# A change to a kernel

A Trainium2 kernel in raw Bass. Each change is traced through the code before it is run; then its result is given, and at the end why.

## The inputs

The reference program's inputs, by name, type and shape:

~~~text
x: float32 [16, 128, 256]
ctx_768: float32 [16, 128, 192]
mask_BxS_bk0: bool [16, 128]
g_xattn: float32 [1]
g_ffn: float32 [1]
L0_xattn_Wq: float32 [256, 256]
L0_xattn_Wkv: float32 [512, 192]
L0_ffn_w_router: float32 [256, 8]
L0_ffn_fc1_w: float32 [8, 256, 512]
L0_ffn_fc2_w: float32 [8, 256, 256]
L0_ffn_gate_w: float32 [256, 512]
L0_ffn_up_w: float32 [256, 512]
L0_ffn_down_w: float32 [512, 256]
~~~

## The kernel

This version passes the check below. Parts that the changes do not touch are left out, as marked.

~~~python
from contextlib import ExitStack
import numpy as np
import concourse.bass as bass
from concourse import mybir
ALU = mybir.AluOpType
ACT = mybir.ActivationFunctionType
F32 = mybir.dt.float32
F32R = mybir.dt.float32r
BF16 = mybir.dt.bfloat16
I32 = mybir.dt.int32
U32 = mybir.dt.uint32
U8 = mybir.dt.uint8
AX_X = mybir.AxisListType.X
P = 128
HEADS = 16
HD = 16
PIECES = 6
VW = HD + 1
NV = 96
Q_SLOTS = [(0, 0), (1, 1), (2, 2), (3, 0), (4, 1), (5, 0)]
K_SLOTS = [(0, 0), (1, 0), (2, 0), (3, 1), (4, 1), (5, 2)]
TURN = 8
CLAMPED = "the tables are clamped to this range on the chip"
HEAD = 5
EPS = 1e-5
TWO_ONES = float(np.array([0x3F803F80], np.uint32).view(np.float32)[0])
class Group:
    def __init__(self, i, c):
        self.i, self.c = i, c
        self.par = c % 2
    def n(self, k, d=0, plus=0):
        const = k * (self.c + d) + plus
        return const if isinstance(self.i, int) else self.i * (2 * k) + const
    def turns(self, k, d=0):
        const = k * ((self.c + d) // 2 + 1)
        return const if isinstance(self.i, int) else self.i * k + const
class Tile:
    def __init__(self, i, c):
        self.i, self.c = i, c
    def n(self, plus=0):
        return self.c + plus if isinstance(self.i, int) else self.i * TURN + (self.c + plus)
    def laps(self, d, more=0):
        const = 16 * ((self.c + d) // 4 + more)
        return const if isinstance(self.i, int) else self.i * (4 * TURN) + const
    def since(self, first):
        return not isinstance(self.i, int) or self.c >= first
def build_program(nc, x, ctx_t, mask, gates, wq, wk, wv, w_router, fc1, fc2, gate_w, up_w, down_w, out):
    T, D = x.shape
    B = T // P
    G = B // 2
    TG = 2 * P
    KC = ctx_t.shape[0]
    E = w_router.shape[2]
    FI = fc1.shape[2] // 2
    ISH = gate_w.shape[2]
    R = T + P
    NULL_ROW = E * R
    NT = (2 * T + E * (P - 1)) // P
    ROW = D + 2
    CH = 4
    NCH = B // CH
    NJ = ISH // P
    xs = nc.dram_tensor("dispatched", (NULL_ROW + P, ROW), F32, kind="Internal").ap()
    ys = nc.dram_tensor("expert_rows", (2 * T, D), F32, kind="Internal").ap()
    x_view = x.rearrange("(b p) d -> p b d", p=P)
    out_view = out.rearrange("(b p) d -> p b d", p=P)
    y_view = ys.rearrange("(k b p) d -> p k b d", k=2, p=P)
    with ExitStack() as es:
        start = {}
        def sb(name, shape, dt=F32):
            start[name] = nc.sbuf_base
            return es.enter_context(nc.sbuf_tensor(name, shape, dt))
        def over(name, place, shape, words=0):
            return nc.alloc_sbuf_tensor_at(name, shape, F32R, offset=start[place] + 4 * words)
        def sem(name):
            return es.enter_context(nc.semaphore(name))
        wq_s = sb("wq_s", [P, 2, 2, P])
        wk_s = sb("wk_s", [KC, 2, 2, P])
        wv_s = sb("wv_s", [KC, 2, D])
        wr_s = sb("wr_s", [P, 2, NV])
        fc1_s = sb("fc1_s", [P, 2 * E, 2 * FI])
        fc2_s = sb("fc2_s", [P, 2 * E, D])
        gate_s = sb("gate_s", [P, 2, ISH])
        up_s = sb("up_s", [P, 2, ISH])
        down_s = sb("down_s", [P, NJ, D])
        x_all = sb("x_all", [P, B, D])
        xt_all = sb("xt_all", [P, 2, T])
# ... lines 88 to 90 left out
        xn_t = work[:, 2 * D:4 * D].rearrange("p (k t) -> p k t", k=2)
        q_rest = work[:, 4 * D:6 * D]
        k_rest = work[:, 6 * D:8 * D]
        q_pc = work[:, 8 * D:11 * D].bitcast(BF16).rearrange("p (s t) -> p s t", s=3)
        k_pc = work[:, 11 * D:14 * D].bitcast(BF16).rearrange("p (s t) -> p s t", s=3)
        stacks = sb("stacks", [P, 2, 2, HEADS, TG], BF16)
        q_st, k_st = stacks[:, 0], stacks[:, 1]
        v_s = sb("v_s", [P, 2, 2, VW * (HEADS - 1) + NV + 1])
        probs = sb("probs", [P, 4, 8, P])
        row_s = sb("row_s", [P, 2, 4, ROW])
        xt_grp = sb("xt_grp", [P, 2, TG])
        att = sb("att", [P, D])
        hid_0 = sb("hid_0", [P, NJ, CH * P])
        sig_0 = sb("sig_0", [P, 2, CH * P])
        ident = sb("ident", [P, P])
        ident_b = sb("ident_b", [P, P], BF16)
        before = sb("before", [P, P], BF16)
        ones_b = sb("ones_b", [P, P], BF16)
        ones_r = sb("ones_r", [1, P])
        mask_u = sb("mask_u", [P, B // 4], U32)
        mask_f = sb("mask_f", [P, B])
# ... lines 112 to 150 left out
        t_f = sb("t_f", [1, NT])
        tri_f = sb("tri_f", [1, 8, 8])
        c_f = sb("c_f", [1, 8])
        c_up = sb("c_up", [1, 8], I32)
        c_sh = sb("c_sh", [1, 8], I32)
        nt_f = sb("nt_f", [1, 8])
        end_m = sb("end_m", [1, 8, 8])
        end_f = sb("end_f", [1, 8])
        jump = sb("jump", [1, 8])
        past = sb("past", [1, NT, 8])
        past_j = sb("past_j", [1, NT, 8])
        eid_f = sb("eid_f", [1, NT])
        base_f = sb("base_f", [1, NT])
        base_g = sb("base_g", [1, NT])
        eid_i = sb("eid_i", [1, NT], I32)
        base_i = sb("base_i", [1, NT], I32)
        pad_f = sb("pad_f", [1, 8])
        pad_i = sb("pad_i", [1, 8], I32)
        zrow = sb("zrow", [P, ROW])
        wt = sb("wt", [P, 4])
        st_f = stacks[:, :, :, :, :].rearrange("p s a h t -> p (s a h t)").bitcast(F32)
        q_f, k_f = st_f[:, 0:8192 // 2], st_f[:, 8192 // 2:8192]
        fc1_hi, fc1_lo = over("fc1_hi", "stacks", [P, 2 * E, 2 * FI]), over("fc1_lo", "fc1_s", [P, 2 * E, 2 * FI])
        gate_hi, gate_lo = over("gate_hi", "work", [P, 2, ISH]), over("gate_lo", "gate_s", [P, 2, ISH])
        up_hi, up_lo = over("up_hi", "work", [P, 2, ISH], 2 * ISH), over("up_lo", "up_s", [P, 2, ISH])
        down_hi, down_lo = over("down_hi", "work", [P, NJ, D], 4 * ISH), over("down_lo", "down_s", [P, NJ, D])
        xt_hi = over("xt_hi", "hid_0", [P, 4, CH * P])
        xt_lo = over("xt_lo", "xt_all", [P, 2, T])
        hid_hi = over("hid_hi", "stacks", [P, NJ, CH * P], 4096)
        hid_lo = over("hid_lo", "stacks", [P, NJ, CH * P], 4096 + NJ * CH * P)
        sil_sh = sig_0[:, :, :]
        y_in = [q_f[:, 0:8 * D].rearrange("p (k t d) -> p k t d", k=2, t=CH),
                q_f[:, 8 * D:16 * D].rearrange("p (k t d) -> p k t d", k=2, t=CH)]
        pf = probs[:, :, :, :].rearrange("p a h t -> p (a h t)")
        xs_in = pf[:, 0:4 * ROW].rearrange("p (r c) -> p r c", r=4)
        hid_1 = pf[:, 2048:4096].rearrange("p (j t) -> p j t", j=NJ)
        o0 = 4 * ROW
        xs_hi = over("xs_hi", "probs", [P, 2, 2, P], o0)
        xs_lo = over("xs_lo", "sig_0", [P, 2, 2, P])
        o0 += 4 * P
        sil = pf[:, o0:o0 + 2 * FI].rearrange("p (r c) -> p r c", r=2)
        o0 += 2 * FI
        act = pf[:, o0:o0 + 2 * FI].rearrange("p (r c) -> p r c", r=2)
        o0 += 2 * FI
        act_t = pf[:, o0:o0 + 4 * P].rearrange("p (r k t) -> p r k t", r=2, k=2)
        y_out = v_s[:, :, :, :].rearrange("p a b c -> p (a b c)")[:, 0:4 * D].rearrange("p (r c) -> p r c", r=4)
        dst_u = slot_u[:, 0, :]
        ps = es.enter_context(nc.psum_tensor("ps", [P, 8, 512], F32))
        ps_s = ps[:, 0:2, :].rearrange("p b (h t) -> p (b h) t", h=4)
        ps_t = ps[:, 2:4, :].rearrange("p b (h t) -> p (b h) t", h=4)
        ps_o = ps[:, 4, :]
        ps_a = ps[:, 5, :].rearrange("p (k t) -> p k t", k=2)
        ps_b = ps[:, 6, :].rearrange("p (c t) -> p c t", c=2)
        ps_c = ps[:, 7, :]
# ... lines 205 to 208 left out
        names = """x_in0 x_in1 x_rest ctx_in0 ctx_in1 wq_in wk_in wv_in kones_ok small_in wr_in ffn_in fc1_in fc2_in
            const_ok tanh_ok gates_done zero_row_ok v_ones_ok wr_ok mask_ok
            ln1_var rs1_ok rm1_ok xn_ok xnt_done xnt_ok q_done k_done v_done q1_ok q2_ok q3_ok k1_ok k2_ok k3_ok
            qr_ok kr_ok qst0 qst1 kst0 kst1 v_ok s_done max_ok pieces_ok maxt_done maxt_ok rows_in0 rows_in1
            st_done probs_ok pv_done o_read ln2_var rs2_ok xn2_ok dup_ok x2t_done xt_ok xt_out router_done lg_read
            dif_ok ex_ok oh_ok cum_ok pos_done pos_read slots_ok scat0 scat1 table_ok pad_out
            dve_link pool_link act_link
            gu_done sil_ok hid_ok down_done base_ok
            tile_in0 tile_in1 tile_in2 tile_in3 xst_done xst_ok h_done silm_ok act_ok actt_done actt_ok y_done y_ok
            dst_ok ysc0 ysc1 ysc2 ysc3 y_in0 y_in1 y_added sig_ok out_done
            fhi_ok flo_ok high_ok low_ok xlo_ok prod_ok hhi_ok""".split()
        S = {n: sem(n) for n in names}
        x_in0, x_in1, x_rest = S["x_in0"], S["x_in1"], S["x_rest"]
        wq_in, wk_in, wv_in, kones_ok = S["wq_in"], S["wk_in"], S["wv_in"], S["kones_ok"]
        small_in, wr_in, ffn_in, fc1_in, fc2_in = S["small_in"], S["wr_in"], S["ffn_in"], S["fc1_in"], S["fc2_in"]
        ctx_in = [S["ctx_in0"], S["ctx_in1"]]
        const_ok, tanh_ok, gates_done, zero_row_ok = S["const_ok"], S["tanh_ok"], S["gates_done"], S["zero_row_ok"]
        v_ones_ok, wr_ok, mask_ok, ln1_var, rs1_ok, rm1_ok = (S["v_ones_ok"], S["wr_ok"], S["mask_ok"], S["ln1_var"],
                                                              S["rs1_ok"], S["rm1_ok"])
        xn_ok, xnt_done, xnt_ok, q_done, k_done, v_done = (S["xn_ok"], S["xnt_done"], S["xnt_ok"], S["q_done"],
# ... lines 229 to 237 left out
        x2t_done, xt_ok, xt_out, router_done, lg_read = (S["x2t_done"], S["xt_ok"], S["xt_out"], S["router_done"],
                                                         S["lg_read"])
        dif_ok, ex_ok, oh_ok, pos_done, pos_read, slots_ok = (S["dif_ok"], S["ex_ok"], S["oh_ok"], S["pos_done"],
                                                              S["pos_read"], S["slots_ok"])
        scat = [S["scat0"], S["scat1"]]
        cum_ok = S["cum_ok"]
        table_ok, pad_out = S["table_ok"], S["pad_out"]
        dve_link, pool_link = S["dve_link"], S["pool_link"]
        gu_done, sil_ok, hid_ok, down_done, base_ok = (S["gu_done"], S["sil_ok"], S["hid_ok"], S["down_done"],
                                                       S["base_ok"])
        tile_in = [S[f"tile_in{r}"] for r in range(4)]
        ysc = [S[f"ysc{r}"] for r in range(4)]
        y_got = [S["y_in0"], S["y_in1"]]
        xst_done, xst_ok, h_done, silm_ok, act_ok = (S["xst_done"], S["xst_ok"], S["h_done"], S["silm_ok"],
                                                     S["act_ok"])
        actt_done, actt_ok, y_done, y_ok, dst_ok = (S["actt_done"], S["actt_ok"], S["y_done"], S["y_ok"],
                                                    S["dst_ok"])
        fhi_ok, flo_ok, high_ok, low_ok = S["fhi_ok"], S["flo_ok"], S["high_ok"], S["low_ok"]
        xlo_ok, prod_ok, hhi_ok = S["xlo_ok"], S["prod_ok"], S["hhi_ok"]
        y_added, sig_ok, out_done = S["y_added"], S["sig_ok"], S["out_done"]
        def held(eng, value):
            return value if isinstance(value, int) else eng.to_reg(value)
        def attention_steps(eng, body):
            def step(i, c):
                body(Group(i, c), now=0 <= c < G, soon=-1 <= c < G - 1, later=c < G - 2, past=c >= 1)
            step(0, -2)
            step(0, -1)
            step(0, 0)
            with eng.Fori(0, (G - 4) // 2) as i:
                step(i, 1)
                step(i, 2)
            for c in range(G - 3, G + 1):
                step(0, c)
        def expert_steps(eng, body, load=None):
            def run(i, c, n):
                values = load(i, c, n) if load else None
                for r in range(n):
                    body(Tile(i, c + r), *([values[r]] if load else []))
            turns = (NT - HEAD) // TURN
            run(0, 0, HEAD)
            with eng.Fori(0, turns) as i:
                run(i, HEAD, TURN)
            run(0, HEAD + TURN * turns, NT - HEAD - TURN * turns)
        block = es.enter_context(nc.Block())
        @block.sync
        def _(sp):
            sp.dma_start(x_all[:, 0:2, :], x_view[:, 0:2, :]).then_inc(x_in0, 16)
            sp.sem_inc(xt_out, 16)
            def load_k(g, par, count):
                if g.c >= 1:
                    old = held(sp, g.n(4))
                    sp.wait_ge(small_in, 32)
                    sp.wait_ge(st_done, old)
                for piece, ready in ((0, k1_ok), (1, k2_ok), (2, k3_ok)):
                    sp.wait_ge(ready, count)
                    for s, p in K_SLOTS:
                        if p == piece:
                            sp.dma_start(k_st[HD * s:HD * s + HD, par].rearrange("p h t -> p (h t)"),
                                         k_pc[:, p, :]).then_inc(kst[par], 16)
            def body(g, now, soon, later, past):
                pn = 1 - g.par
                if later:
# ... lines 300 to 315 left out
                if past:
                    sp.wait_ge(xt_ok, g.n(1))
                    off = g.n(TG, -1)
                    dst = xt_all[:, :, off:off + TG] if isinstance(off, int) else xt_all[:, :, bass.ds(off, TG)]
                    sp.dma_start(dst, xt_grp[:, :, :]).then_inc(xt_out, 16)
                if soon:
                    e2 = g.n(2, 1)
                    part = slice(e2, e2 + 2) if isinstance(e2, int) else bass.ds(e2, 2)
                    sp.dma_start(fc1_s[:, part, :], fc1[:, part, :]).then_inc(fc1_in, 16)
                    sp.dma_start(fc2_s[:, part, :], fc2[:, part, :]).then_inc(fc2_in, 16)
                if later:
                    if now:
# ... lines 328 to 343 left out
            sp.wait_ge(zero_row_ok, 1)
            sp.wait_ge(table_ok, 1)
            pads = nc.values_load_multi_w_load_instructions(
                pad_i[0:1, :], engines=[mybir.EngineType.SP], min_val=0, max_val=NULL_ROW - P)[1]
            for e in range(E):
                sp.dma_start(xs[bass.ds(pads[e], P), :], zrow[:, :]).then_inc(pad_out, 16)
            first = nc.values_load_multi_w_load_instructions(
                base_i[0:1, 0:HEAD], engines=[mybir.EngineType.SP], min_val=0, max_val=NULL_ROW, skip_runtime_bounds_check_because=CLAMPED)[1]
            sp.wait_ge(scat[0], 64 * (G // 2))
            sp.wait_ge(scat[1], 64 * (G // 2) + 16)
            sp.wait_ge(pad_out, 16 * E)
            def first_rows(i, c, n):
                at = base_i[0:1, c:c + n] if isinstance(i, int) else base_i[0:1, bass.ds(i * TURN + c, n)]
                return nc.values_load_multi_w_load_instructions(
                    at, engines=[mybir.EngineType.SP], min_val=0, max_val=NULL_ROW, skip_runtime_bounds_check_because=CLAMPED)[1]
            def load_tile(t, row):
                r = t.c % 4
                if t.since(4):
                    sp.wait_ge(xst_done, t.n(-3))
                    sp.wait_ge(dst_ok, t.n(-3))
                sp.dma_start(xs_in[:, r, :], xs[bass.ds(row, P), :]).then_inc(tile_in[r], 16)
# ... lines 365 to 407 left out
            def low_of_fc1(e):
                w = fc1_s[:, 2 * e:2 * e + 2, :]
                pool.wait_ge(fhi_ok, e + 1)
                nc.gpsimd.tensor_tensor(fc1_lo[:, 2 * e:2 * e + 2, :], w, fc1_hi[:, 2 * e:2 * e + 2, :].bitcast(F32),
                                        ALU.subtract).then_inc(flo_ok, 1)
            def third_of_k(g, count):
                pool.wait_ge(k2_ok, count)
                if g.c >= 0:
                    pool.wait_ge(kst[g.par], g.turns(96))
                nc.gpsimd.tensor_tensor(k_pc[:, 2, :], k_rest[:, :], k_pc[:, 1, :], ALU.subtract).then_inc(k3_ok, 1)
# ... lines 418 to 457 left out
            def low_half(low, w, high):
                nc.gpsimd.tensor_tensor(low, w, high.bitcast(F32), ALU.subtract).then_inc(low_ok, 1)
# ... lines 460 to 481 left out
        def _(sa):
            sa.dma_start(wk_s[:, :, :, :], wk).then_inc(wk_in, 16)
            sa.dma_start(wq_s[:, :, :, :], wq).then_inc(wq_in, 16)
            def first_of_k(g, count, bank):
                sa.wait_ge(k_done, count)
                if g.c >= 0:
                    sa.wait_ge(kst[g.par], g.turns(96))
                nc.scalar.activation(k_pc[:, 0, :], ps[:, bank, :], ACT.Copy).then_inc(k1_ok, 1)
            def second_of_k(count):
                sa.wait_ge(kr_ok, count)
                nc.scalar.activation(k_pc[:, 1, :], k_rest[:, :], ACT.Copy).then_inc(k2_ok, 1)
            def high_of_fc1(e):
                sa.wait_ge(fc1_in, 16 * E)
                nc.scalar.activation(fc1_hi[:, 2 * e:2 * e + 2, :], fc1_s[:, 2 * e:2 * e + 2, :],
                                     ACT.Copy).then_inc(fhi_ok, 1)
            def gate_tanh(j):
                sa.wait_ge(gu_done, j + 1)
                if j >= 2:
                    sa.wait_ge(hid_ok, j - 1)
                nc.scalar.activation(sig_0[:, j % 2], ps[:, 5, :], ACT.Tanh, scale=0.5).then_inc(sig_ok, 1)
            def body(g, now, soon, later, past):
                pn = 1 - g.par
                def exp(j, h):
                    sa.wait_ge(st_done, g.n(4, 0, 2 * j + h + 1))
                    if not (isinstance(g.i, int) and g.c == 0):
                        sa.wait_ge(pv_done, g.n(4, -1, 2 * j + h + 1))
                    nc.scalar.activation(probs[:, 2 * j + h], ps_t, ACT.Exp, scale=HD ** -0.5).then_inc(probs_ok, 1)
                def max_rows(j, d):
                    par = (g.par + d) % 2
# ... lines 511 to 515 left out
                    sa.wait_ge(maxt_done, count)
                    nc.scalar.activation(mx_t[:, j, :], ps_m, ACT.Copy).then_inc(maxt_ok, 1)
                    sa.wait_ge(small_in, 32)
                    sa.wait_ge(maxt_ok, count)
# ... lines 520 to 526 left out
                if soon:
# ... lines 528 to 533 left out
                    nc.scalar.activation(dst, ps[:, 5, :].rearrange("p (j h e) -> p j h e", j=2, h=HEADS),
                                         ACT.Copy).then_inc(v_ok, 1)
                if past:
                    sa.wait_ge(x2t_done, g.n(1))
                    sa.wait_ge(xt_out, g.n(16))
                    nc.scalar.activation(xt_grp[:, :, :], ps_x, ACT.Copy).then_inc(xt_ok, 1)
                if now:
                    exp(0, 0)
                if g.c >= 0 and soon:
                    second_of_k(g.n(1, 2))
                if past:
                    sa.wait_ge(xn2_ok, g.n(2))
                    nc.scalar.activation(row_s[:, pn, 3, 0:D], row_s[:, pn, 2, 0:D], ACT.Copy).then_inc(dup_ok, 1)
                if now:
                    exp(0, 1)
# ... lines 549 to 555 left out
                if later:
                    sa.wait_ge(xnt_done, g.n(1, 3))
                    if g.c >= -1:
                        sa.wait_ge(q_done, g.n(1, 2))
                    nc.scalar.activation(xn_t[:, :, :], ps_b, ACT.Copy).then_inc(xnt_ok, 1)
                if now:
                    exp(1, 0)
                    sa.wait_ge(xn2_ok, g.n(2, 0, 1))
                    nc.scalar.activation(row_s[:, g.par, 1, 0:D], row_s[:, g.par, 0, 0:D],
                                         ACT.Copy).then_inc(dup_ok, 1)
                if later:
                    sa.wait_ge(q_done, g.n(1, 3))
                    if g.c >= -1:
                        sa.wait_ge(qst[pn], g.turns(96, 1))
                    nc.scalar.activation(q_pc[:, 0, :], ps[:, 6, :], ACT.Copy).then_inc(q1_ok, 1)
                if g.c == G - 2:
                    gate_tanh(0)
# ... lines 573 to 576 left out
                if later:
                    sa.wait_ge(qr_ok, g.n(1, 3))
                    nc.scalar.activation(q_pc[:, 1, :], q_rest[:, :], ACT.Copy).then_inc(q2_ok, 1)
                if g.c == -2:
                    sa.wait_ge(gates_done, 1)
# ... lines 582 to 586 left out
                if g.c == G - 1:
                    for e in range(4):
                        high_of_fc1(e)
                    gate_tanh(3)
            attention_steps(sa, body)
            def gate_silu(c, j):
                sa.wait_ge(gu_done, c * NJ + j + 1)
                sa.wait_ge(hid_ok, c * NJ + j - 1)
                nc.scalar.activation(sil_sh[:, j % 2], ps[:, j % 2, :], ACT.Silu).then_inc(sil_ok, 1)
            for j in range(NJ):
                gate_silu(1, j)
            def high_half(out, w):
                nc.scalar.activation(out, w, ACT.Copy).then_inc(high_ok, 1)
            def rows_in_halves(t, d):
                par = (t.c + d) % 2
                sa.wait_ge(xst_done, t.n(d + 1))
                if t.since(2 - d):
                    sa.wait_ge(h_done, t.n(d - 1))
                nc.scalar.activation(xs_hi[:, par],
                                     ps[:, par, 0:2 * P].rearrange("p (k t) -> p k t", k=2),
                                     ACT.Copy).then_inc(xst_ok, 1)
            def expert_silu(t, d):
                par = (t.c + d) % 2
                sa.wait_ge(h_done, t.n(d + 1))
                if t.since(2 - d):
                    sa.wait_ge(act_ok, t.n(d - 1))
                nc.scalar.activation(sil[:, par], ps[:, 2 + par, 0:FI], ACT.Silu).then_inc(silm_ok, 1)
            def expert_y(t, d):
                r = (t.c + d) % 4
                sa.wait_ge(y_done, t.n(d + 1))
                if t.since(4 - d):
                    sa.wait_ge(ysc[r], t.laps(d))
                nc.scalar.activation(y_out[:, r, :], ps[:, 5 + r % 2, 0:D], ACT.Copy,
                                     scale=wt[:, r:r + 1]).then_inc(y_ok, 1)
            def step(t):
                if t.c + 2 < NT:
                    rows_in_halves(t, 2)
                if t.c + 1 < NT:
                    expert_silu(t, 1)
                if t.since(1):
                    expert_y(t, -1)
                if isinstance(t.i, int):
                    if t.c < 3:
                        high_half((gate_hi, up_hi, down_hi)[t.c][:, :, :], (gate_s, up_s, down_s)[t.c][:, :, :])
                    elif t.c < 5:
                        if t.c == 3:
                            sa.wait_ge(xt_out, 16 * (G + 1))
                        high_half(xt_hi[:, 2 * t.c - 6:2 * t.c - 4, :],
                                  xt_all[:, :, CH * P * (t.c - 1):CH * P * t.c])
# ... lines 636 to 640 left out
            with sa.Fori(2, NCH) as c:
                for j in range(NJ):
                    gate_silu(c, j)
                    sa.wait_ge(prod_ok, c * NJ + (j + 1 - 2 * NJ))
                    if j == 0:
                        sa.wait_ge(down_done, c * CH)
                    nc.scalar.activation(hid_hi[:, j, :], sil_sh[:, j % 2], ACT.Copy).then_inc(hhi_ok, 1)
        @block.vector
        def _(ve):
            links = [0]
            def link(ins):
                links[0] += 1
                ins.then_inc(dve_link, 1)
                ve.wait_ge(dve_link, links[0])
            def relink():
                if links[0]:
                    ve.wait_ge(dve_link, links[0])
                    ve.sem_clear(dve_link)
                    links[0] = 0
# ... lines 660 to 662 left out
            def stats(b0, b1):
                for b in range(b0, b1):
                    nc.vector.bn_stats(st1[:, b, :], x_all[:, b, :]).then_inc(dve_link, 1)
                links[0] += b1 - b0
                ve.wait_ge(dve_link, links[0])
                for b in range(b0, b1):
                    nc.vector.bn_aggr(mv1[:, b, :], st1[:, b, :]).then_inc(dve_link, 1)
                links[0] += b1 - b0
                ve.wait_ge(dve_link, links[0])
                nc.vector.tensor_scalar(ve1[:, b0:b1], mv1[:, b0:b1, 1], EPS, None, ALU.add).then_inc(ln1_var, 1)
            def first_norm():
                ve.wait_ge(x_in0, 16)
                stats(0, 2)
                ve.wait_ge(small_in, 32)
                link(nc.vector.tensor_copy(mask_f[:, :], mask_u[:, :].bitcast(U8)))
                ve.wait_ge(rs1_ok, 1)
                link(nc.vector.tensor_tensor(rm1[:, 0:2], rs1[:, 0:2], mask_f[:, 0:2], ALU.mult))
            def rest_of_k(g, count, bank):
                ve.wait_ge(k1_ok, count)
                if g.c >= 0:
                    ve.wait_ge(k3_ok, g.n(1, 1))
                nc.vector.tensor_tensor(k_rest[:, :], ps[:, bank, :], k_pc[:, 0, :], ALU.subtract).then_inc(kr_ok, 1)
            def gated(j):
                ve.wait_ge(sig_ok, j + 1)
                link(nc.vector.scalar_tensor_tensor(sig_0[:, j % 2], sig_0[:, j % 2], 1.0, ps[:, 5, :],
                                                    ALU.add, ALU.mult))
                nc.vector.scalar_tensor_tensor(hid_0[:, j, :], sig_0[:, j % 2], 0.5, ps[:, 6, :],
                                               ALU.mult, ALU.mult).then_inc(hid_ok, 1)
            def norm1(g):
                b = g.n(2, 2)
                for j in range(2):
                    at = b + j
                    if isinstance(at, int):
                        src, mean, rstd = x_all[:, at, :], mv1[:, at, 0:1], rm1[:, at:at + 1]
                    else:
                        src = x_all[:, bass.ds(at, 1), :].rearrange("p a d -> p (a d)")
                        mean = mv1[:, bass.ds(at, 1), 0:1].rearrange("p a d -> p (a d)")
                        rstd = rm1[:, bass.ds(at, 1)]
                    nc.vector.tensor_scalar(xn[:, j, :], src, mean, rstd, ALU.subtract, ALU.mult).then_inc(xn_ok, 1)
            def maxima(g, j, h, d=0):
                ve.wait_ge(s_done, g.n(4, d, 2 * j + h + 1))
                nc.vector.reduce_max(mx[:, 8 * h:8 * h + 8], ps_s, AX_X).then_inc(max_ok, 1)
            def pieces(g, j, d=0):
                ve.wait_ge(max_ok, g.n(4, d, 2 * j + 2))
                if not (isinstance(g.i, int) and g.c + d == 0 and j == 0):
                    ve.wait_ge(maxt_done, g.n(2, d, j))
                link(nc.vector.tensor_scalar(mx_pc[:, 0, :], mx[:, :], -1.0, None, ALU.mult))
                link(nc.vector.scalar_tensor_tensor(mx_rest[:, :], mx[:, :], -1.0, mx_pc[:, 0, :],
                                                    ALU.mult, ALU.subtract))
                link(nc.vector.tensor_copy(mx_pc[:, 1, :], mx_rest[:, :]))
                nc.vector.tensor_tensor(mx_pc[:, 2, :], mx_rest[:, :], mx_pc[:, 1, :],
                                        ALU.subtract).then_inc(pieces_ok, 1)
# ... lines 715 to 729 left out
            def norm2(g, j, d=0):
                par = (g.c + d) % 2
                ve.wait_ge(rs2_ok, g.n(2, d, j + 1))
                if j == 0 and g.c + d >= 1:
                    ve.wait_ge(scat[par], g.turns(64, d - 2) + 16 * par)
                b = g.n(2, d, j)
                xb = x_all[:, b, :] if isinstance(b, int) else x_all[:, bass.ds(b, 1), :].rearrange("p a d -> p (a d)")
                nc.vector.tensor_scalar(row_s[:, par, 2 * j, 0:D], xb, mv2[:, j, 0:1], rs2[:, j:j + 1],
                                        ALU.subtract, ALU.mult).then_inc(xn2_ok, 1)
            def body(g, now, soon, later, past):
# ... lines 740 to 826 left out
                if later:
                    ve.wait_ge(q1_ok, g.n(1, 3))
                    if g.c >= -1:
                        ve.wait_ge(q3_ok, g.n(1, 2))
                    nc.vector.tensor_tensor(q_rest[:, :], ps[:, 6, :], q_pc[:, 0, :], ALU.subtract).then_inc(qr_ok, 1)
                if soon:
                    maxima(g, 0, 1, 1)
# ... lines 834 to 851 left out
            def sum_and_add(c, at, banks):
                for t in range(CH):
                    ve.wait_ge(down_done, c * CH + t + 1 if c >= 1 else (t | 1) + 1)
                    xb = x_all[:, at + t, :] if isinstance(at, int) else x_all[:, bass.ds(at + t, 1), :].rearrange(
                        "p a d -> p (a d)")
                    nc.vector.scalar_tensor_tensor(xb, banks[t], tg[:, 1:2], xb, ALU.mult, ALU.add
                                                   ).then_inc(base_ok, 1)
            def times(c, j):
                ve.wait_ge(sil_ok, j + 1)
                nc.vector.tensor_tensor(hid_1[:, j, :], ps[:, 2 + j % 2, :], sil_sh[:, j % 2], ALU.mult
                                        ).then_inc(hid_ok, 1)
# ... lines 863 to 880 left out
                                    jump[:, :].unsqueeze(1).broadcast_to([1, NT, 8]), ALU.mult
                                    ).then_inc(dve_link, 1)
            links[0] += 1
            link(nc.vector.reduce_sum(eid_f[:, :], past[:, :, :], AX_X))
            link(nc.vector.reduce_sum(base_f[:, :], past_j[:, :, :], AX_X))
            link(nc.vector.scalar_tensor_tensor(base_g[:, :], t_f[:, :], float(P), base_f[:, :], ALU.mult, ALU.add))
            link(nc.vector.tensor_scalar(eid_i[:, :], eid_f[:, :], float(E - 1), None, ALU.min))
            nc.vector.tensor_scalar(base_i[:, :], base_g[:, :], float(NULL_ROW), None, ALU.min).then_inc(table_ok, 1)
            sum_and_add(0, 0, sums_0)
            for j in range(1, NJ):
                times(1, j)
            def expert_rows(t, d):
                par = (t.c + d) % 2
                ve.wait_ge(xst_ok, t.n(d + 1))
                if t.since(2 - d):
                    ve.wait_ge(h_done, t.n(d - 1))
                nc.vector.tensor_tensor(xs_lo[:, par],
                                        ps[:, par, 0:2 * P].rearrange("p (k t) -> p k t", k=2), xs_hi[:, par].bitcast(F32),
                                        ALU.subtract).then_inc(xlo_ok, 1)
            def expert_dst(t, d):
                r = (t.c + d) % 4
                ve.wait_ge(tile_in[r], t.laps(d, 1))
                if t.since(4 - d):
                    ve.wait_ge(ysc[r], t.laps(d))
                nc.vector.tensor_copy(wt[:, r:r + 1], xs_in[:, r, D + 1:D + 2])
                nc.vector.tensor_scalar(dst_u[:, r:r + 1], xs_in[:, r, D:D + 1], -1.0, float(2 * T),
                                        ALU.mult, ALU.add).then_inc(dst_ok, 1)
            def expert_act(t, d):
                par = (t.c + d) % 2
                ve.wait_ge(silm_ok, t.n(d + 1))
                if t.since(2 - d):
                    ve.wait_ge(actt_done, t.n(d - 1))
                nc.vector.tensor_tensor(act[:, par], ps[:, 2 + par, FI:2 * FI], sil[:, par], ALU.mult
                                        ).then_inc(act_ok, 1)
            def expert_actt(t):
                par = t.c % 2
                ve.wait_ge(actt_done, t.n(1))
                if t.since(2):
                    ve.wait_ge(y_done, t.n(-1))
                nc.vector.tensor_copy(act_t[:, par], ps[:, 4, 0:2 * P].rearrange("p (k t) -> p k t", k=2)
                                      ).then_inc(actt_ok, 1)
            def step(t):
                if t.c + 2 < NT:
                    expert_rows(t, 2)
                if t.c + 1 < NT:
                    expert_act(t, 1)
                    expert_dst(t, 1)
                expert_actt(t)
            expert_dst(Tile(0, 0), 0)
            expert_rows(Tile(0, 0), 0)
# ... lines 931 to 934 left out
            def add_rows(c):
                ve.wait_ge(y_got[c % 2], 32 * (c // 2 + 1))
                if c < NCH - 1:
                    ve.wait_ge(base_ok, CH * (c + 1))
                xc = x_all[:, CH * c:CH * c + CH, :]
                link(nc.vector.tensor_tensor(xc, xc, y_in[c % 2][:, 0], ALU.add))
                nc.vector.tensor_tensor(xc, xc, y_in[c % 2][:, 1], ALU.add).then_inc(y_added, 1)
            def product(c, j):
                ve.wait_ge(sil_ok, (c - 1) * NJ + j + 1)
                nc.vector.tensor_tensor(sil_sh[:, j % 2], ps[:, 2 + j % 2, :], sil_sh[:, j % 2], ALU.mult
                                        ).then_inc(prod_ok, 1)
            for c in range(2, NCH):
                for j in range(NJ):
                    product(c, j)
                    ve.wait_ge(hhi_ok, (c - 2) * NJ + j + 1)
                    nc.vector.tensor_tensor(hid_lo[:, j, :], sil_sh[:, j % 2], hid_hi[:, j, :].bitcast(F32),
                                            ALU.subtract).then_inc(hid_ok, 1)
                    if j == 1:
                        add_rows(2 * c - 4)
# ... lines 954 to 958 left out
        def _(pe):
            def gate_up_1(j):
                if j == 0:
                    pe.wait_ge(xt_out, 16 * 5)
                if j >= 2:
                    pe.wait_ge(hid_ok, NJ + j - 1)
                for w, bank in ((gate_s, j % 2), (up_s, 2 + j % 2)):
                    for k in range(2):
                        last = nc.tensor.matmul(ps[:, bank, :], w[:, k, P * j:P * j + P],
                                                xt_all[:, k, CH * P:2 * CH * P], start=k == 0, stop=k == 1)
                last.then_inc(gu_done, 1)
            def body(g, now, soon, later, past):
                pn = 1 - g.par
                def keys(bank, par, count):
                    for c in range(2):
                        for k in range(2):
                            last = nc.tensor.matmul(ps[:, bank, TG * c:TG * c + TG], wk_s[:, k, c, :],
                                                    ctx_s[:, par, k, :], start=k == 0, stop=k == 1)
                        if c == 0:
                            yield
                    last.then_inc(k_done, 1)
                    yield
                def keys_now(*at):
                    for _ in keys(*at):
                        pass
                def values_proj():
                    if g.c == -1:
                        pe.wait_ge(wv_in, 16)
                        pe.wait_ge(kr_ok, 1)
                    if now:
                        pe.wait_ge(v_ok, g.n(1, 1))
                    for j in range(2):
                        for k in range(2):
                            last = nc.tensor.matmul(ps[:, 5, D * j:D * j + D], ctx_s[:, pn, k, P * j:P * j + P],
                                                    wv_s[:, k, :], start=k == 0, stop=k == 1)
                    last.then_inc(v_done, 1)
                def gate_up_0(j):
                    if j == 0:
                        pe.wait_ge(ffn_in, 48)
                        pe.wait_ge(xt_out, 16 * 3)
                        pe.wait_ge(v_ok, G)
                        pe.wait_ge(kr_ok, G)
# ... lines 1001 to 1007 left out
                def scores(j, h, d=0):
                    par = (g.c + d) % 2
                    if not (isinstance(g.i, int) and g.c + d == 0 and j == 0 and h == 0):
                        pe.wait_ge(max_ok, g.n(4, d, 2 * j + h))
                    for n in range(8):
                        at = (slice(0, 96), par, 8 * h + n, slice(P * j, P * j + P))
                        last = nc.tensor.matmul(ps_s[:, n, :], q_st[at], k_st[at], start=True, stop=True)
                    last.then_inc(s_done, 1)
                def scores_t(j, h):
                    if h == 0:
                        pe.wait_ge(rows_in[j], g.n(16, 1))
                    if not (isinstance(g.i, int) and g.c == 0 and j == 0 and h == 0):
                        pe.wait_ge(probs_ok, g.n(4, 0, 2 * j + h))
                    for n in range(8):
                        at = (slice(0, 99), g.par, 8 * h + n, slice(P * j, P * j + P))
                        last = nc.tensor.matmul(ps_t[:, n, :], k_st[at], q_st[at], start=True, stop=True)
                    last.then_inc(st_done, 1)
# ... lines 1025 to 1037 left out
                def max_rows(j, d, bank_read):
                    ready, read = held(pe, g.n(2, d, j + 1)), held(pe, g.n(1))
                    pe.wait_ge(const_ok, 9)
                    if g.c == -1:
                        pe.wait_ge(tanh_ok, 1)
                    if past:
                        pe.wait_ge(bank_read, read)
                    pe.wait_ge(pieces_ok, ready)
                    nc.tensor.matmul(ps_m, mx_pc[:, :, :].rearrange("p c h -> p (c h)"), ident_b[:, :],
                                     is_transpose=True, start=True, stop=True).then_inc(maxt_done, 1)
# ... lines 1048 to 1167 left out
            def expert_x(t, d):
                r = (t.c + d) % 4
                pe.wait_ge(tile_in[r], t.laps(d, 1))
                if t.since(2 - d):
                    pe.wait_ge(xlo_ok, t.n(d - 1))
                for k in range(2):
                    last = nc.tensor.matmul(ps[:, r % 2, P * k:P * k + P], xs_in[:, r, P * k:P * k + P], ident[:, :],
                                            is_transpose=True, start=True, stop=True)
                last.then_inc(xst_done, 1)
            def experts_of(i, c, n):
                first = max(c - 1, 0)
                count = n + 2 if not isinstance(i, int) else min(c + n + 1, NT) - first
                at = eid_i[0:1, first:first + count] if isinstance(i, int) else eid_i[0:1, bass.ds(i * TURN + first, count)]
                e = list(nc.values_load_multi_w_load_instructions(
                    at, engines=[mybir.EngineType.PE], min_val=0, max_val=E - 1, skip_runtime_bounds_check_because=CLAMPED)[1])
                if c == 0:
                    e = [None] + e
                e.append(None)
                return [e[r:r + 3] for r in range(n)]
            pe.wait_ge(table_ok, 1)
            first_ids = experts_of(0, 0, HEAD)
            pe.wait_ge(base_ok, CH)
            for i in range(NJ):
# ... lines 1191 to 1194 left out
                for t in range(CH):
                    last = nc.tensor.matmul(sums[t], hid_1[:, i, P * t:P * t + P], down_s[:, i, :],
                                            start=i == 0, stop=i == NJ - 1)
                    if i == NJ - 1:
                        last.then_inc(down_done, 1)
            def products(out, high, low, x_high, x_low, first, last):
                for n, (a, b) in enumerate(((high, x_high), (high, x_low), (low, x_high))):
                    ins = nc.tensor.matmul(out, a, b, start=first and n == 0,
                                           stop=last and n == 2)
                return ins
            def shared(c):
                def gate_up(j):
                    if j >= 2:
                        pe.wait_ge(prod_ok, c * NJ + (j - 1 - 2 * NJ))
                    for high, low, bank in ((gate_hi, gate_lo, j % 2), (up_hi, up_lo, 2 + j % 2)):
                        for k in range(2):
                            cols = slice(P * j, P * j + P)
                            x_high = xt_hi[:, bass.ds(c * 2 + (k - 4), 1), :].rearrange("p a t -> p (a t)")
                            last = products(ps[:, bank, :], high[:, k, cols], low[:, k, cols], x_high,
                                            xt_lo[:, k, bass.ds(c * (CH * P), CH * P)], k == 0, k == 1)
                    last.then_inc(gu_done, 1)
                def down(j):
                    pe.wait_ge(hid_ok, c * NJ + j + 1)
                    if j == 0:
                        pe.wait_ge(base_ok, c * CH)
                    for t in range(CH):
                        rows = slice(P * t, P * t + P)
                        last = products(sums[t], hid_hi[:, j, rows], hid_lo[:, j, rows], down_hi[:, j, :],
                                        down_lo[:, j, :], j == 0, j == NJ - 1)
                        if j == NJ - 1:
                            last.then_inc(down_done, 1)
                gate_up(0)
                gate_up(1)
                for j in range(NJ):
                    if j + 2 < NJ:
                        gate_up(j + 2)
                    down(j)
            pe.wait_ge(xt_out, 16 * (G + 1))
            pe.wait_ge(fc1_in, 16 * E)
            pe.wait_ge(fc2_in, 16 * E)
            pe.wait_ge(flo_ok, E)
            def expert_h(t, d, e):
                par = (t.c + d) % 2
                pe.wait_ge(xlo_ok, t.n(d + 1))
                if t.since(2 - d):
                    pe.wait_ge(act_ok, t.n(d - 1))
                for k in range(2):
                    w_high = fc1_hi[:, bass.ds(e * 2 + k, 1), :].rearrange("p a n -> p (a n)")
                    w_low = fc1_lo[:, bass.ds(e * 2 + k, 1), :].rearrange("p a n -> p (a n)")
                    last = products(ps[:, 2 + par, :], xs_hi[:, par, k, :], xs_lo[:, par, k, :], w_high, w_low,
                                    k == 0, k == 1)
                last.then_inc(h_done, 1)
            def expert_at(t, d):
                pe.wait_ge(act_ok, t.n(d + 1))
                if t.since(1 - d):
                    pe.wait_ge(actt_ok, t.n(d))
                for k in range(2):
                    last = nc.tensor.matmul(ps[:, 4, P * k:P * k + P], act[:, (t.c + d) % 2, P * k:P * k + P], ident[:, :],
                                            is_transpose=True, start=True, stop=True)
                last.then_inc(actt_done, 1)
            def expert_y(t, d, e):
                par = (t.c + d) % 2
                pe.wait_ge(actt_ok, t.n(d + 1))
                if t.since(2 - d):
                    pe.wait_ge(y_ok, t.n(d - 1))
                for k in range(2):
                    w = fc2_s[:, bass.ds(e * 2 + k, 1), :].rearrange("p a n -> p (a n)")
                    last = nc.tensor.matmul(ps[:, 5 + par, 0:D], act_t[:, par, k, :], w, start=k == 0, stop=k == 1)
                last.then_inc(y_done, 1)
            final = [None]
            def step(t, e):
                if t.c == 0:
                    expert_h(t, 0, e[1])
                    pe.wait_ge(base_ok, 2 * CH)
                else:
                    expert_at(t, -1)
                if t.c + 2 < NT:
                    expert_x(t, 2)
                if t.c + 1 < NT:
                    expert_h(t, 1, e[2])
                if t.since(1):
                    expert_y(t, -1, e[0])
                final[0] = e[1]
            expert_steps(pe, step, lambda i, c, n: first_ids if c == 0 else experts_of(i, c, n))
            expert_at(Tile(0, NT), -1)
            expert_y(Tile(0, NT), -1, final[0])
            pe.wait_ge(low_ok, 5)
            pe.wait_ge(y_ok, NT)
            with pe.Fori(2, NCH) as c:
                shared(c)
def kernel(x, ctx_768, mask_BxS_bk0, g_xattn, g_ffn, L0_xattn_Wq, L0_xattn_Wkv, L0_ffn_w_router,
# ... lines 1286 to 1289 left out
    def tiles(w, p):
        w = np.asarray(w)
        w = w.reshape(*w.shape[:-2], w.shape[-2] // p, p, w.shape[-1])
        return np.moveaxis(w, -2, 0)
# ... lines 1294 to 1317 left out
    args = [nc.dram_tensor(n, a.shape, mybir.dt.from_np(a.dtype), kind="ExternalInput").ap()
            for n, a in arrays.items()]
    out = nc.dram_tensor("out", (batch * seq, d), F32, kind="ExternalOutput").ap()
# ... lines 1321 to 1324 left out
~~~

## The check

Each version is built for the chip and then run in the instruction-level simulator with its race detector on. The run must end, and the outputs must be finite and agree with the reference within bounds. A version can fail by a data race, a semaphore race, a deadlock, NaN or inf, wrong values, a read of memory that it has not written, or a refusal by the build. The simulator fills memory that was never written with NaN and refuses most reads of bytes that still belong to an earlier tile.

## Change 1, to the kernel above

~~~diff
--- before.py
+++ after.py
@@ -68,13 +68,19 @@
     with ExitStack() as es:
         start = {}
         def sb(name, shape, dt=F32):
-            start[name] = nc.sbuf_base
+            start[name] = (nc.sbuf_base + 31) // 32 * 32
             return es.enter_context(nc.sbuf_tensor(name, shape, dt))
         def over(name, place, shape, words=0):
             return nc.alloc_sbuf_tensor_at(name, shape, F32R, offset=start[place] + 4 * words)
         def sem(name):
             return es.enter_context(nc.semaphore(name))
+        row_s = sb("row_s", [P, 2, 4, ROW])
+        xt_grp = sb("xt_grp", [P, 2, TG])
+        att = sb("att", [P, D])
+        past = sb("past", [1, NT, 8])
+        past_j = sb("past_j", [1, NT, 8])
         wq_s = sb("wq_s", [P, 2, 2, P])
+        sb("spare", [P, P])
         wk_s = sb("wk_s", [KC, 2, 2, P])
         wv_s = sb("wv_s", [KC, 2, D])
         wr_s = sb("wr_s", [P, 2, NV])
@@ -97,9 +103,6 @@
         q_st, k_st = stacks[:, 0], stacks[:, 1]
         v_s = sb("v_s", [P, 2, 2, VW * (HEADS - 1) + NV + 1])
         probs = sb("probs", [P, 4, 8, P])
-        row_s = sb("row_s", [P, 2, 4, ROW])
-        xt_grp = sb("xt_grp", [P, 2, TG])
-        att = sb("att", [P, D])
         hid_0 = sb("hid_0", [P, NJ, CH * P])
         sig_0 = sb("sig_0", [P, 2, CH * P])
         ident = sb("ident", [P, P])
@@ -157,8 +160,6 @@
         end_m = sb("end_m", [1, 8, 8])
         end_f = sb("end_f", [1, 8])
         jump = sb("jump", [1, 8])
-        past = sb("past", [1, NT, 8])
-        past_j = sb("past_j", [1, NT, 8])
         eid_f = sb("eid_f", [1, NT])
         base_f = sb("base_f", [1, NT])
         base_g = sb("base_g", [1, NT])
@@ -171,6 +172,8 @@
         st_f = stacks[:, :, :, :, :].rearrange("p s a h t -> p (s a h t)").bitcast(F32)
         q_f, k_f = st_f[:, 0:8192 // 2], st_f[:, 8192 // 2:8192]
         fc1_hi, fc1_lo = over("fc1_hi", "stacks", [P, 2 * E, 2 * FI]), over("fc1_lo", "fc1_s", [P, 2 * E, 2 * FI])
+        fc2_hi, fc2_lo = over("fc2_hi", "row_s", [P, 2 * E, D]), over("fc2_lo", "fc2_s", [P, 2 * E, D])
+        assert start["row_s"] + 4 * 2 * E * D <= start["spare"] + 4 * P
         gate_hi, gate_lo = over("gate_hi", "work", [P, 2, ISH]), over("gate_lo", "gate_s", [P, 2, ISH])
         up_hi, up_lo = over("up_hi", "work", [P, 2, ISH], 2 * ISH), over("up_lo", "up_s", [P, 2, ISH])
         down_hi, down_lo = over("down_hi", "work", [P, NJ, D], 4 * ISH), over("down_lo", "down_s", [P, NJ, D])
@@ -192,7 +195,7 @@
         o0 += 2 * FI
         act = pf[:, o0:o0 + 2 * FI].rearrange("p (r c) -> p r c", r=2)
         o0 += 2 * FI
-        act_t = pf[:, o0:o0 + 4 * P].rearrange("p (r k t) -> p r k t", r=2, k=2)
+        act_hi, act_lo = over("act_hi", "probs", [P, 2, 2, P], o0), over("act_lo", "sig_0", [P, 2, 2, P], 4 * P)
         y_out = v_s[:, :, :, :].rearrange("p a b c -> p (a b c)")[:, 0:4 * D].rearrange("p (r c) -> p r c", r=4)
         dst_u = slot_u[:, 0, :]
         ps = es.enter_context(nc.psum_tensor("ps", [P, 8, 512], F32))
@@ -216,7 +219,7 @@
             gu_done sil_ok hid_ok down_done base_ok
             tile_in0 tile_in1 tile_in2 tile_in3 xst_done xst_ok h_done silm_ok act_ok actt_done actt_ok y_done y_ok
             dst_ok ysc0 ysc1 ysc2 ysc3 y_in0 y_in1 y_added sig_ok out_done
-            fhi_ok flo_ok high_ok low_ok xlo_ok prod_ok hhi_ok""".split()
+            fhi_ok flo_ok high_ok low_ok xlo_ok prod_ok hhi_ok f2hi_ok f2lo_ok ahi_ok""".split()
         S = {n: sem(n) for n in names}
         x_in0, x_in1, x_rest = S["x_in0"], S["x_in1"], S["x_rest"]
         wq_in, wk_in, wv_in, kones_ok = S["wq_in"], S["wk_in"], S["wv_in"], S["kones_ok"]
@@ -253,6 +256,7 @@
         actt_done, actt_ok, y_done, y_ok, dst_ok = (S["actt_done"], S["actt_ok"], S["y_done"], S["y_ok"],
                                                     S["dst_ok"])
         fhi_ok, flo_ok, high_ok, low_ok = S["fhi_ok"], S["flo_ok"], S["high_ok"], S["low_ok"]
+        f2hi_ok, f2lo_ok, ahi_ok = S["f2hi_ok"], S["f2lo_ok"], S["ahi_ok"]
         xlo_ok, prod_ok, hhi_ok = S["xlo_ok"], S["prod_ok"], S["hhi_ok"]
         y_added, sig_ok, out_done = S["y_added"], S["sig_ok"], S["out_done"]
         def held(eng, value):
@@ -593,8 +597,18 @@
                 sa.wait_ge(gu_done, c * NJ + j + 1)
                 sa.wait_ge(hid_ok, c * NJ + j - 1)
                 nc.scalar.activation(sil_sh[:, j % 2], ps[:, j % 2, :], ACT.Silu).then_inc(sil_ok, 1)
-            for j in range(NJ):
-                gate_silu(1, j)
+            gate_silu(1, 0)
+            gate_silu(1, 1)
+            sa.wait_ge(fc2_in, 16 * E)
+            sa.wait_ge(table_ok, 1)
+            sa.wait_ge(xt_out, 16 * (G + 1))
+            sa.wait_ge(scat[0], 64 * (G // 2))
+            sa.wait_ge(scat[1], 64 * (G // 2) + 16)
+            for e in range(E):
+                nc.scalar.activation(fc2_hi[:, 2 * e:2 * e + 2, :], fc2_s[:, 2 * e:2 * e + 2, :],
+                                     ACT.Copy).then_inc(f2hi_ok, 1)
+            gate_silu(1, 2)
+            gate_silu(1, 3)
             def high_half(out, w):
                 nc.scalar.activation(out, w, ACT.Copy).then_inc(high_ok, 1)
             def rows_in_halves(t, d):
@@ -887,8 +901,13 @@
             link(nc.vector.tensor_scalar(eid_i[:, :], eid_f[:, :], float(E - 1), None, ALU.min))
             nc.vector.tensor_scalar(base_i[:, :], base_g[:, :], float(NULL_ROW), None, ALU.min).then_inc(table_ok, 1)
             sum_and_add(0, 0, sums_0)
-            for j in range(1, NJ):
-                times(1, j)
+            times(1, 1)
+            for e in range(E):
+                ve.wait_ge(f2hi_ok, e + 1)
+                nc.vector.tensor_tensor(fc2_lo[:, 2 * e:2 * e + 2, :], fc2_s[:, 2 * e:2 * e + 2, :],
+                                        fc2_hi[:, 2 * e:2 * e + 2, :].bitcast(F32), ALU.subtract).then_inc(f2lo_ok, 1)
+            times(1, 2)
+            times(1, 3)
             def expert_rows(t, d):
                 par = (t.c + d) % 2
                 ve.wait_ge(xst_ok, t.n(d + 1))
@@ -917,8 +936,11 @@
                 ve.wait_ge(actt_done, t.n(1))
                 if t.since(2):
                     ve.wait_ge(y_done, t.n(-1))
-                nc.vector.tensor_copy(act_t[:, par], ps[:, 4, 0:2 * P].rearrange("p (k t) -> p k t", k=2)
-                                      ).then_inc(actt_ok, 1)
+                whole = ps[:, 4, 0:2 * P].rearrange("p (k t) -> p k t", k=2)
+                nc.vector.tensor_copy(act_hi[:, par], whole).then_inc(ahi_ok, 1)
+                ve.wait_ge(ahi_ok, t.n(1))
+                nc.vector.tensor_tensor(act_lo[:, par], whole, act_hi[:, par].bitcast(F32),
+                                        ALU.subtract).then_inc(actt_ok, 1)
             def step(t):
                 if t.c + 2 < NT:
                     expert_rows(t, 2)
@@ -1233,6 +1255,7 @@
             pe.wait_ge(fc1_in, 16 * E)
             pe.wait_ge(fc2_in, 16 * E)
             pe.wait_ge(flo_ok, E)
+            pe.wait_ge(f2lo_ok, E)
             def expert_h(t, d, e):
                 par = (t.c + d) % 2
                 pe.wait_ge(xlo_ok, t.n(d + 1))
@@ -1258,8 +1281,10 @@
                 if t.since(2 - d):
                     pe.wait_ge(y_ok, t.n(d - 1))
                 for k in range(2):
-                    w = fc2_s[:, bass.ds(e * 2 + k, 1), :].rearrange("p a n -> p (a n)")
-                    last = nc.tensor.matmul(ps[:, 5 + par, 0:D], act_t[:, par, k, :], w, start=k == 0, stop=k == 1)
+                    w_high = fc2_hi[:, bass.ds(e * 2 + k, 1), :].rearrange("p a n -> p (a n)")
+                    w_low = fc2_lo[:, bass.ds(e * 2 + k, 1), :].rearrange("p a n -> p (a n)")
+                    last = products(ps[:, 5 + par, 0:D], act_hi[:, par, k, :], act_lo[:, par, k, :], w_high, w_low,
+                                    k == 0, k == 1)
                 last.then_inc(y_done, 1)
             final = [None]
             def step(t, e):
~~~

### Trace

1. The hunks, in order.
 - `sb` rounds the recorded `start` up to 32 bytes.
 - `row_s`, `xt_grp`, `att`, `past`, `past_j` move to the front of SBUF, before `wq_s`. A new `spare` [P, P] follows `wq_s`.
 - `fc2_hi` is laid over the block that starts at `row_s`, `fc2_lo` over `fc2_s`, with an assert on the span.
 - `act_t` becomes `act_hi` (in `probs`) and `act_lo` (in `sig_0`, word 512 on).
 - Semaphores `f2hi_ok`, `f2lo_ok`, `ahi_ok` are new.
 - ScalarE: after `gate_silu(1, 1)` come five waits and E copies, then j = 2, 3.
 - VectorE: after `times(1, 1)` come E subtracts, then j = 2, 3.
 - `expert_actt` writes two halves from bank 4.
 - PE waits for `f2lo_ok`, and `expert_y` uses `products` on banks 5 and 6.

2. Sizes. `HEADS * HD` gives D = 256, and the 8-wide tables suggest E = 8. With T = 2048, B = 16, G = 8, NCH = 4 and NT = (4096 + 1016) // 128 = 39. The block is `row_s` 2·4·258·4 = 8256 B, `xt_grp` 2048, `att` 1024, `past` and `past_j` 1248 each, `wq_s` 2048, `spare` 512. The sum is 16384 B, and `fc2_hi` needs 4·16·256 = 16384 B. The assert holds with equality, so `wk_s` is not touched. A larger T only enlarges `past`.

3. Does the rounding of `start` disagree with the real addresses? 8256 = 258·32 and 1248 = 39·32. The others before `stacks`, `probs` and `sig_0` are multiples of 32 too (`wr_s` 768, `v_s` 5632). The rounding changes nothing for them. Net growth is 512 B. The printed large tensors plus small ones come to roughly 205,000 B against about 208 KiB; the left-out declarations prevent a full total, but the growth is small.

4. `fc2_hi` overwrites live buffers, so who still reads each?
 - `row_s`: the scatters read it; `sa.wait_ge(scat[0], 64 * (G // 2))` and `scat[1]` at +16 are the same final counts (256 and 272) that SP takes. PE's transposes of it precede `x2t_done`, which ScalarE waited for in `body` up to G.
 - `xt_grp`: SP's copy out is closed by `xt_out` at 16·(G+1) = 144, which is the initial 16 plus 8 copies. PE's router read precedes the logits and slots on which the last scatter depends; the scatter lines are left out, but a scatter needs its slots.
 - `past`, `past_j`: the reductions go through `link`, and `table_ok` comes after them on VectorE.
 - `wq_s`: read by the q projections; ScalarE waited for `q_done` up to `g.n(1, 3)` at c = G-3, which is G.
 - `att`: its accesses are in left-out lines. It feeds the second norm, whose rows are scattered, so the `scat` counts follow it.

5. `fc2_hi` reads `fc2_s`: `fc2_in` reaches 16 per group over `soon`, c = -1 to 6, eight transfers, 128 = 16·E. This is the full count, which the Trainium skill (DMA: Bandwidth & Descriptors) says is the only value that means all data landed.

6. `fc2_lo` is written in place over `fc2_s`. For each e the ScalarE read has completed, since VectorE waits for `f2hi_ok` at e + 1. Slices of different e are disjoint. PE waits for `f2lo_ok` at 8, which covers both halves through the VectorE wait. Both inputs start at partition 0 in SBUF, and the destination has the same element order as the first source.

7. Could the new ScalarE waits form a cycle? ScalarE stops after `gate_silu(1, 1)` for `table_ok`. VectorE before that needs `times(1, 0)`, thus `sil_ok` 1, already given. The table arithmetic uses its own links; its left-out part sits between printed DVE links. `sum_and_add(0, ...)` comes after `table_ok` and needs `down_done` of chunk 0, which gates none of the new ScalarE waits. The scatters and `xt_out` need ScalarE's `xt_ok` and `dup_ok` from `body`, all issued earlier.
 VectorE next takes `times(1, 1)` with `sil_ok` 2, then waits for `f2hi_ok`, which needs no later VectorE work. Then `gate_silu(1, 2)` needs `hid_ok` NJ + 1 = 5, from `times(1, 0)`; j = 3 needs 6, from `times(1, 1)`. PE's `gate_up_1(2)` and `(3)` need the same 5 and 6. Neither side depends on what comes after its own stop.

8. Placement of `act_hi`: o0 runs 1032, 1544, 2056, 2568, so it takes words 2568 to 3079 of `probs`, the old `act_t` extent. It overlaps `hid_1` for j = 1, read by PE in chunk 1's `down`. The first write follows `actt_done` 1, and PE completes matmuls in program order with `expert_at` after that `down`.

9. Placement of `act_lo`: words 512 to 1023 of `sig_0`, exactly `sil_sh[:, 1]`; `xs_lo` holds words 0 to 511. The last reader before it is `times(1, 3)`, whose `hid_ok` 8 PE waits for before it raises the `actt_done` that VectorE awaits, and the writer `gate_silu(1, 3)` is closed by `sil_ok`. Could chunk 2's silu overwrite it early? `gate_silu(c, 1)` needs a later `gu_done`, and PE issues that only after `pe.wait_ge(y_ok, NT)`, so every `expert_y` is complete.

10. `expert_actt` by hand. Tile 0: `actt_done` 1, copy, `ahi_ok` 1, subtract, `actt_ok` 1. Tile 2: waits `y_done` 1, so PE has read parity 0. At i = 1, c = 5 (tile 13), the count is 8 + 6 = 14 for both `actt_done` and `ahi_ok`, and `y_done` is 12, covering tile 11 of the same parity. Tile 38 asks for 39. The self-wait settles the read-after-write, which the Trainium skill (VectorE: DVE Perf Modes) says a DRAIN does not make safe. Bank 4: `expert_at` waits for `actt_ok` at the previous tile, incremented by the second reader, so both reads are over.

11. `expert_y`: six matmuls per tile, `start` only on k = 0, n = 0, `stop` on k = 1, n = 2. One accumulation group in bank 5 + par, 256 columns wide. All four operands are float32r and written under those names by ScalarE or VectorE. Three products leave out only low·low, a tiny term. The `y_ok` wait protects the bank as before.

12. Remaining: nothing reads `act_t` in the printed code any more, and `spare` is only read as the tail of `fc2_hi`, after the copy of e = 7 writes it. `ahi_ok` has one incrementer, VectorE, and the other new semaphores one each; none is cleared.

13. Weighing. The riskiest access is the write of `fc2_hi` over `row_s`, `xt_grp` and `wq_s`; the lines `sa.wait_ge(scat[1], 64 * (G // 2) + 16)` and `sa.wait_ge(xt_out, 16 * (G + 1))` close it. What is left is unseen use of `att` and the space total. The forecast is a pass.

Verdict before the run: it passes the check (chance of passing: 86 in 100).

### Result

The version passed the check.

## Why change 1 passed

A near version failed with a data race:

~~~text
RaceCondition: Single-core race (core 0)
WRITE(fc2_hi_51) without proper synchronization with prior op READ(xt_grp) that updates xt_out to 144, but this WRITE only waited on xt_out >= 128. The prior op is SDMA packets on HWDGE queue of SP (qSPDynamicHW) engines 0,1,2,3,4,5,6,7,8,9,10,11,12,13,14,15 (#137 on engine 0).
Prior Instruction I-316 :  SP DMACopy wait:S[xt_ok]>=8 out=[dt.float32@xt_all_set+1792:[[4096, 128], [2048, 2], [1, 256]]] in=[dt.float32@xt_grp_set:[[512, 128], [256, 2], [1, 256]]] queue=qSPDynamicHW mode=Copy oob_is_err=True cce_op=AluOpType.bypass single_packet=False ant_dge_precooked=False  update:S[xt_out]+=16
[cut]
~~~

From that version to this one:

~~~diff
--- before.py
+++ after.py
@@ -602,4 +602,5 @@
             sa.wait_ge(fc2_in, 16 * E)
             sa.wait_ge(table_ok, 1)
+            sa.wait_ge(xt_out, 16 * (G + 1))
             sa.wait_ge(scat[0], 64 * (G // 2))
             sa.wait_ge(scat[1], 64 * (G // 2) + 16)
~~~

The riskiest change is laying `fc2_hi` over the block from `row_s`, because `xt_grp` inside it is the source of SP's copies into `xt_all`. In `body`, ScalarE's last wait on that semaphore is `sa.wait_ge(xt_out, g.n(16))` at c = G = 8, so 128. It covers the initial increment of 16 and seven copies. The eighth copy waits for `xt_ok` at 8 and raises `xt_out` to 144.

The near version lacks `sa.wait_ge(xt_out, 16 * (G + 1))`. Its message names exactly this pair: the `fc2_hi` write waited only on `xt_out >= 128`, while I-316 reads `xt_grp` and updates the count to 144. The restored line waits for 144. That wait orders the write after the read.

The deciding rule comes from the message and from the code's counts: a compute write over a DMA's source must be ordered after that DMA's completion, for example by a wait on its full count. The DMA skill page agrees that only the full count says a transfer is complete. The `scat` waits at 256 and 272 cover the scatters out of `row_s`, and `table_ok` covers `past` and `past_j`. Removing those waits is not run. A simulator pass settles nothing about the chip.

The trace in hindsight. The forecast was right. Step 4 decided it: it counts 16 plus eight copies as 144 and ties `xt_grp` to that wait. One statement is incomplete: step 8 says "It overlaps `hid_1` for j = 1". Words 2568 to 3079 also cover 3072 to 3079, the first eight words of j = 2; the closing order, `expert_at` after chunk 1's `down`, covers both. The block sum of 16384 B and the counts 14, 12 and 39 recount correctly. The result settles, for the simulator, the open doubts on `att` and on total space. The ordering of `att`, the router's read of `xt_grp` and `times(1, 0)` in steps 4 and 7 rested on left-out lines.

To carry over. When a new buffer is laid over older ones, compare the count that the writer's earlier waits cover, directly or through another engine's wait, with the final count of every DMA that reads the covered bytes; here 128 was one copy short of 144.
